# A change to a kernel

A Trainium2 kernel in raw Bass. Each change is traced through the code before it is run; then its result is given, and at the end why.

## The inputs

The reference program's inputs, by name, type and shape:

~~~text
x: float32 [4, 256, 256]
ctx_1024: float32 [4, 256, 128]
g_xattn: float32 [1]
g_ffn: float32 [1]
L0_xattn_in_proj_w: float32 [256, 128]
L0_xattn_conv_w: float32 [256, 4]
L0_xattn_conv_b: float32 [256]
L0_xattn_x_proj_w: float32 [40, 256]
L0_xattn_dt_proj_w: float32 [256, 8]
L0_xattn_dt_proj_b: float32 [256]
L0_xattn_A_log: float32 [256, 16]
L0_xattn_D: float32 [256]
L0_ffn_w_gate: float32 [1024, 256]
L0_ffn_w_up: float32 [1024, 256]
L0_ffn_w_down: float32 [256, 1024]
~~~

## The kernel

This version passes the check below. Parts that the changes do not touch are left out, as marked.

~~~python
import math
from contextlib import ExitStack
import concourse.bass as bass
from concourse import mybir
F32 = mybir.dt.float32
BF16 = mybir.dt.bfloat16
ALU = mybir.AluOpType
ACT = mybir.ActivationFunctionType
AX = mybir.AxisListType
P = 128
B, L, E = 4, 256, 256
DM, DS, DR, DC = 128, 16, 8, 4
I = 1024
HALF = E // P
LC = L // P
NI = I // P
NB = 2
STEPS = DS // NB
DVE_DRIVES = 2
AHEAD = 4
RING = 4
STATES = 3
# ... lines 23 to 29 left out
class Chain:
    def __init__(self, sem, per_batch):
        self.sem, self.per_batch = sem, per_batch
    def begin(self, eng, batch):
        self.eng, self.base, self.count = eng, batch * self.per_batch, 0
        return self
    def __call__(self, ins):
        self.count += 1
        ins.then_inc(self.sem, 1)
        self.eng.wait_ge(self.sem, self.base + self.count)
    def end(self):
        assert self.count == self.per_batch, (self.count, self.per_batch)
def gated_ssm_ffn(nc, x, ctx_1024, g_xattn, g_ffn, in_proj_w, conv_w, conv_b, x_proj_w, dt_proj_w, dt_proj_b,
                  A_log, D, w_gate, w_up, w_down, ident, hadamard, out):
    stack = ExitStack()
    with stack:
        def sb(name, shape, dt=F32):
            return stack.enter_context(nc.sbuf_tensor(name, shape, dt))
        def sem(name):
            return stack.enter_context(nc.semaphore(name))
# ... lines 50 to 52 left out
        id32 = sb("id32", [P, P])
# ... lines 54 to 60 left out
        xpwT = sb("xpwT", [P, HALF, DT0 + DR])
# ... lines 62 to 68 left out
        aneg = sb("aneg", [P, HALF, DS])
# ... lines 70 to 83 left out
        szT = sb("szT", [P, LC, E])
        conv = sb("conv", [P, HALF, L])
        u = sb("u", [P, 3, HALF, L])
        bc3 = sb("bc3", [3 * 2 * DS, B, L], BF16)
        high = sb("high", [2 * 2 * DS, L], BF16)
        rest = sb("rest", [2 * 2 * DS, L])
# ... lines 90 to 93 left out
        spr = sb("spr", [P, HALF, L])
        spm = spa
# ... lines 96 to 104 stand in the diff
        st2 = sb("st2", [P, LC, 6])
        mv2 = sb("mv2", [P, LC, 2])
# ... lines 107 to 112 left out
        xn = sb("xn", [P, LC, E])
# ... lines 114 to 118 left out
        q = sb("q", [P, LC, E], BF16)
        qT = sb("qT", [P, HALF, L], BF16)
        wnat = sb("wnat", [P, 3, 2 * I])
# ... lines 122 to 127 stand in the diff
        wdn = sb("wdn", [P, 1])
        inter = wnat[:, 0].rearrange("p (t n) -> p t n", t=LC)
# ... lines 130 to 138 left out
        ot = sb("ot", [P, LC, E])
        BC, GP, UP = (stack.enter_context(nc.psum_tensor(n, [P, 2 * 512], F32)) for n in ("BC", "GP", "UP"))
        PB, PC = BC[:, 0:512], BC[:, 512:1024]
        PY = stack.enter_context(nc.psum_tensor("PY", [P, 512], F32))
        yg = PY[:].rearrange("p (c e) -> p c e", c=LC)
        X = stack.enter_context(nc.psum_tensor("X", [P, 512], F32))[:]
        bank4, bank5 = GP[:, 0:512], GP[:, 512:1024]
# ... lines 146 to 150 left out
        ld_consts, ld_ctx0, ld_inw, ld_taps, ld_small, ld_ctx, ld_x, ld_had, ld_gate = (
            sem(n) for n in ("ld_consts", "ld_ctx0", "ld_inw", "ld_taps", "ld_small", "ld_ctx", "ld_x", "ld_had",
                             "ld_gate"))
        ld_conv, ld_w = sem("ld_conv"), [sem(f"ld_w{i}") for i in range(3)]
        zeroed, consts, decay_zeroed = sem("zeroed"), sem("consts"), sem("decay_zeroed")
        pe_setup, act_setup, dve_setup = sem("pe_setup"), sem("act_setup"), sem("dve_setup")
        act_gate, dve_aneg, dve_consts = sem("act_gate"), sem("dve_aneg"), sem("dve_consts")
        dve_stat1, act_r1, dve_r1 = sem("dve_stat1"), sem("act_r1"), sem("dve_r1")
        wabs_done, pe_wsum, dve_winv, pool_wt, dve_wq, pe_wT, dve_wT = (
            sem(n) for n in ("wabs_done", "pe_wsum", "dve_winv", "pool_wt", "dve_wq", "pe_wT", "dve_wT"))
        act_tap, dve_conv, dve_drive = sem("act_tap"), sem("dve_conv"), sem("dve_drive")
        had_built, dve_fold, pool_fold_last = sem("had_built"), sem("dve_fold"), sem("pool_fold_last")
        pe_B, act_B, act_decay, pool_drive, dve_scan, pe_C, dve_prod, pe_acc = (
            sem(n) for n in ("pe_B", "act_B", "act_decay", "pool_drive", "dve_scan", "pe_C", "dve_prod", "pe_acc"))
        pe_xin, dve_inwk, act_conv, act_u, pe_xdbl, dve_split, act_dtlo, pe_draw = (
            sem(n) for n in ("pe_xin", "dve_inwk", "act_conv", "act_u", "pe_xdbl", "dve_split", "act_dtlo", "pe_draw"))
        act_spread, act_sp, delta_ready, du_ready, pool_zn, act_sz, pe_szT, act_szT, pe_y, dve_x2 = (
# ... lines 168 to 173 stand in the diff
            sem(n) for n in ("dve_stat2", "act_r2", "dve_q", "pe_qT", "dve_qT", "pe_gate", "pe_up", "act_sg", "dve_mul"))
        pool_fold, pe_tp, act_tp, pe_h, dve_sc, act_tq, dve_q2, pe_q2T, dve_q2T, pe_dn, dve_out = (
            sem(n) for n in ("pool_fold", "pe_tp", "act_tp", "pe_h", "dve_sc", "act_tq", "dve_q2", "pe_q2T", "dve_q2T",
                             "pe_dn", "dve_out"))
        stored = [sem(f"stored_{t}") for t in range(LC)]
        pool_front_link = Chain(sem("pool_front_link"), 4)
        dve_front_link = Chain(sem("dve_front_link"), 3)
        dve_once = sem("dve_once")
        act_r2_link = Chain(sem("act_r2_link"), 1)
        act_sp_link = Chain(sem("act_sp_link"), 1)
        pool_stage = sem("pool_stage")
        dve_split_link = Chain(sem("dve_split_link"), 1)
        dve_gs, dve_dq = sem("dve_gs"), sem("dve_dq")
        dve_ln_link = Chain(sem("dve_ln_link"), 6)
        dve_sc_link = Chain(sem("dve_sc_link"), 2)
# ... lines 189 to 194 stand in the diff
            return BC if (f, t) in ((B - 2, 1), (B - 1, 0)) else UP
        def q2_bank(f, t):
            return (bank4 if t == 0 else X) if f < B - 2 else (X if (f, t) == (B - 1, 1) else PY[:])
        def down_bank(f, t):
            return bank5 if f < B - 2 and t == 0 else q2_bank(f, t)
        def drives_before(m):
# ... lines 201 to 207 stand in the diff
            if part == 0:
                eng.wait_ge(act_sp, n + 1)
                link(ops.tensor_scalar(spm[:], spe[:], 1.0, 1.0, ALU.mult, ALU.add))
                link(ops.tensor_scalar(spm[:], spm[:], 1.0, -1.0, ALU.mult, ALU.add))
                link(ops.tensor_tensor(spm[:], spm[:], spe[:], ALU.subtract))
            if part == 1:
                eng.wait_ge(act_decay, STEPS * (n - 1))
                link(ops.tensor_tensor(spl[:], spl[:], spm[:], ALU.subtract))
                ops.tensor_tensor(delta[:, n % 2], spl[:], spr[:], ALU.add).then_inc(delta_ready, 1)
            if part == 2:
                du_of(n, eng, ops)
                link.end()
        def fold_last(t, eng, ops, cols, done):
            eng.wait_ge(dve_mul, LC * (B - 1) + t + 1)
            for i in range(FOLDS):
# ... lines 223 to 225 left out
                ops.tensor_tensor(dst[:, :, 0], src[:, :, 0], src[:, :, 1], ALU.add)
                ops.tensor_tensor(dst[:, :, 1], src[:, :, 0], src[:, :, 1], ALU.subtract).then_inc(done, 1)
                if i + 1 < FOLDS:
                    eng.wait_ge(done, FOLDS * t + i + 1)
        @block.sync
        def _(sp):
# ... lines 232 to 249 left out
            for b in range(B):
                for t in range(LC):
                    sp.wait_ge(dve_out, LC * b + t + 1)
# ... lines 253 to 256 left out
        def _(pe):
# ... lines 258 to 267 left out
            def setup_weights():
                pe.wait_ge(ld_small, 16 * 2)
                for h in range(HALF):
                    last = nc.tensor.transpose(PY[:, P * h:P * h + DR + 2 * DS], xpw[:, P * h:P * (h + 1)],
                                               id32[0:DR + 2 * DS, 0:DR + 2 * DS])
                last.then_inc(pe_setup, 1)
                for h in range(HALF):
                    last = nc.tensor.transpose(PB[0:DT0 + DR, P * h:P * (h + 1)], dtw[:, h], id32[:])
                last.then_inc(pe_setup, 1)
                pe.wait_ge(dve_inwk, 2)
                for k in range(DC):
                    for h in range(HALF):
                        last = nc.tensor.transpose(UP[:, E * k + P * h:E * k + P * (h + 1)], inwk[:, k, h], id32[:])
                last.then_inc(pe_setup, 1)
            def first_in_proj():
                pe.wait_ge(dve_setup, 2)
                for h in range(HALF):
                    last = nc.tensor.matmul(bank4[:, L * h:L * (h + 1)], inw0T[:, P * h:P * (h + 1)], ctxT[:, 0, :],
                                            start=True, stop=True)
                last.then_inc(pe_xin, 1)
            def setup_late():
                pe.wait_ge(ld_ctx, 16)
                pe.wait_ge(act_setup, 1)
                for b in range(1, B):
                    for c in range(LC):
                        at = (b - 1) * L + P * c
# ... lines 294 to 310 stand in the diff
                pe.wait_ge(act_high0, b + 1)
                if m >= 1:
# ... lines 313 to 315 left out
                for n in range(NB):
                    last = nc.tensor.matmul(PC[:, L * n:L * (n + 1)], row_pick(DS + NB * j + n), bc3[:, b, :],
                                            start=True, stop=True)
                last.then_inc(pe_C, 1)
            def row_pick(r):
                return sel[:, r:r + 1].to_broadcast([3 * 2 * DS, P])
            def accumulate(g):
                b, j = divmod(g, STEPS)
# ... lines 324 to 326 left out
                for h in range(HALF):
                    for n in range(NB):
                        for c in range(LC):
                            last = nc.tensor.matmul(PY[:, E * c + P * h:E * c + P * (h + 1)],
                                                    prod[:, g % RING, h, n, P * c:P * (c + 1)], id32[:],
# ... lines 332 to 334 left out
                if j == STEPS - 1:
                    pe.wait_ge(pool_diag, 1)
                    for h in range(HALF):
                        for c in range(LC):
                            last = nc.tensor.matmul(PY[:, E * c + P * h:E * c + P * (h + 1)],
# ... lines 340 to 343 left out
            def in_proj(n, halves=range(HALF)):
                if n == 1:
                    pe.wait_ge(act_setup, 4)
                    pe.wait_ge(dve_split, n)
# ... lines 348 to 354 stand in the diff
                    for d in range(DC):
                        last = nc.tensor.matmul(front_bank(n)[:, L * h + d:L * (h + 1)],
                                                inwT[:, DC - 1 - d, P * h:P * (h + 1)], ctxT[:, n, 0:L - d],
                                                start=(d == 0), stop=(d == DC - 1))
                if h == HALF - 1:
                    last.then_inc(pe_xin, 1)
            def x_dbl(n):
                pe.wait_ge(act_u, n + 1)
                if n == 0:
# ... lines 364 to 374 stand in the diff
                if n == 0:
                    pe.wait_ge(act_setup, 2)
# ... lines 377 to 382 stand in the diff
                last.then_inc(pe_draw, 1)
            def gate_T(k):
                pe.wait_ge(act_sz, k + 1)
                if k >= 1 and k + 1 < B:
                    pe.wait_ge(act_spread, k + 2)
                if k + 1 == B:
                    pe.wait_ge(dve_out, LC * (k - 2))
                for h in range(HALF):
                    for c in range(LC):
                        last = nc.tensor.transpose((bank5 if k == 0 else X)[:, E * c + P * h:E * c + P * (h + 1)],
                                                   sz[:, h, P * c:P * (c + 1)], id32[:])
                last.then_inc(pe_szT, 1)
            def tokens_T(f):
                pe.wait_ge(dve_q, f + 1)
                if f + 1 < B:
                    pe.wait_ge(act_szT, f + 2)
                else:
                    pe.wait_ge(dve_out, LC * (f - 1))
                for c in range(LC):
                    for h in range(HALF):
                        last = nc.tensor.transpose(X.bitcast(BF16)[:, L * h + P * c:L * h + P * (c + 1)],
                                                   q[:, c, P * h:P * (h + 1)], id16[:])
                last.then_inc(pe_qT, 1)
            def gate(f, t):
                pe.wait_ge(dve_qT, f + 1)
                if f == 0 and t == 0:
                    pe.wait_ge(dve_wT, 6)
                    pe.wait_ge(act_spread, 2)
                    pe.wait_ge(act_szT, 1)
                elif t == 0 and f < B - 1:
                    pe.wait_ge(dve_out, LC * (f - 1) + 1)
# ... lines 414 to 417 left out
                elif f == B - 1:
# ... lines 419 to 430 left out
            def inter_T(f, t):
# ... lines 432 to 439 left out
                for a in range(NI):
                    last = nc.tensor.transpose(GP[:, P * a:P * (a + 1)], src[:, t, P * a:P * (a + 1)], id32[:])
                last.then_inc(pe_tp, 1)
            def hadamard_mm(f, t):
                pe.wait_ge(act_tp, LC * f + t + 1)
# ... lines 445 to 451 stand in the diff
                elif f == B - 1:
                    pe.wait_ge(dve_mul, LC * f + 2)
                elif t == 0:
# ... lines 455 to 458 left out
                for a in range(NI):
                    if f < B - 1:
                        last = nc.tensor.matmul(dst[:, E * (a // 2):E * (a // 2 + 1)], hT[:, t, a, :],
                                                had2[:, a % 2].rearrange("p i c -> p (i c)"),
                                                start=(a % 2 == 0), stop=(a % 2 == 1))
                    else:
                        last = nc.tensor.matmul(dst[:, P * a:P * (a + 1)], hT[:, t, a, :], had2[:, 0, 0],
                                                start=True, stop=True)
                last.then_inc(pe_h, 1)
            def q2_T(f, t):
                pe.wait_ge(dve_q2, LC * f + t + 1)
                if f < B - 2 and t == 0:
# ... lines 471 to 478 stand in the diff
                    pe.wait_ge(dve_out, LC * f + t)
                else:
                    pe.wait_ge(dve_qT, B)
# ... lines 482 to 485 left out
            def down(f, t):
                pe.wait_ge(dve_q2T, LC * f + t + 1)
                for a in range(NI):
                    last = nc.tensor.matmul(down_bank(f, t)[:, 0:E], q2T[:, t, a, :], wdT[:, a, :],
                                            start=(a == 0), stop=(a == NI - 1))
                last.then_inc(pe_dn, 1)
# ... lines 492 to 495 left out
            def weight_T(i):
                m, part = divmod(i, 2)
                pe.wait_ge(dve_wq, m + 1)
                if i == 0:
                    pe.wait_ge(dve_winv, 1)
                if i >= 2:
                    pe.wait_ge(dve_wT, i - 1)
                bk = (bank7 if i % 2 == 0 else bank6).bitcast(BF16)
                for k in range(8):
                    if m < 2:
                        blk = wq[:, m].rearrange("p (a h c) -> p h a c", a=NI, h=HALF)[:, part, k, :]
                    else:
                        a, oh = 4 * part + k // 2, k % 2
                        blk = wq[:, m].rearrange("p (o a c) -> p o a c", o=HALF, a=NI)[:, oh, a, :]
                    last = nc.tensor.transpose(bk[:, P * k:P * (k + 1)], blk, id16[:])
                last.then_inc(pe_wT, 1)
# ... lines 512 to 515 left out
            x_dbl(0)
            dt_proj(0)
# ... lines 518 to 529 stand in the diff
                for s in range(STEPS):
                    g = STEPS * k + s
                    if s == 2:
                        if old:
# ... lines 534 to 555 stand in the diff
                            gate_T(0)
                        if k >= 1:
                            gate_T(k)
                    if s == 2:
                        if old:
# ... lines 561 to 580 stand in the diff
                        if old:
                            down(p, 0)
# ... lines 583 to 605 stand in the diff
            hadamard_mm(p, 0)
            inter_T(p, 1)
            tokens_T(f)
# ... lines 609 to 614 left out
            down(p, 0)
# ... lines 616 to 619 left out
            down(p, 1)
# ... lines 621 to 623 left out
            down(f, 0)
            down(f, 1)
        @block.scalar
        def _(act):
            def setup_loads():
                act.dma_start(id32[:], ident).then_inc(ld_consts, 16)
                act.dma_start(cw[:], conv_w.rearrange("(h p) k -> p h k", p=P)).then_inc(ld_taps, 16)
                act.dma_start(gates[:, 0:1], g_xattn.partition_broadcast(P)).then_inc(ld_gate, 16)
                act.dma_start(gates[:, 1:2], g_ffn.partition_broadcast(P)).then_inc(ld_gate, 16)
# ... lines 633 to 653 stand in the diff
                for h in range(HALF):
                    last = nc.scalar.activation(conv[:, h, :], X[:, L * h:L * (h + 1)], ACT.Identity, bias=cb[:, h:h + 1])
                last.then_inc(act_conv, 1)
            def silu_u(n):
                if n == 1:
                    act.wait_ge(pe_xin, n + 1)
                    for h in range(HALF):
                        last = nc.scalar.activation(u[:, n, h], bank4[:, L * h:L * (h + 1)], ACT.Silu, bias=cb[:, h:h + 1])
                    last.then_inc(act_u, 1)
                else:
                    act.wait_ge(act_conv, n - 1)
                    if n >= 3:
                        act.wait_ge(du_ready, n - 2)
# ... lines 667 to 673 left out
            def high_pieces(n):
                act.wait_ge(pe_xdbl, n + 1)
                if n >= 1:
                    act.wait_ge(dve_split, n)
                nc.scalar.copy(high[:], front_bank(n)[0:2 * 2 * DS, 0:L]).then_inc(act_high, 1)
                nc.scalar.copy(bc3[4 * DS:6 * DS, n], front_bank(n)[4 * DS:6 * DS, 0:L]).then_inc(act_high0, 1)
            def dt_rows(n):
                act.wait_ge(pe_xdbl, n + 1)
                nc.scalar.copy(dtlo[DT0:DT0 + DR, :], front_bank(n)[DT0:DT0 + DR, 0:L]).then_inc(act_dtlo, 1)
            def softplus(n):
                link = act_sp_link.begin(act, n)
                act.wait_ge(pe_draw, n + 1)
                if n >= 1:
                    act.wait_ge(delta_ready, n)
                for h in range(HALF):
                    v = dt_bank(n)[:, L * h:L * (h + 1)]
                    nc.scalar.activation(spr[:, h], v, ACT.Relu, bias=dtb[:, h:h + 1])
                    last = nc.scalar.activation(spa[:, h], v, ACT.Abs, bias=dtb[:, h:h + 1])
                last.then_inc(act_spread, 1)
                act.wait_ge(act_spread, n + 1)
                link(nc.scalar.activation(spe[:], spa[:], ACT.Exp, bias=zero_c[:], scale=-1.0))
                nc.scalar.activation(spl[:], spe[:], ACT.Ln, bias=one_c[:]).then_inc(act_sp, 1)
                link.end()
# ... lines 697 to 723 left out
            def inter_out(f, t):
                act.wait_ge(pe_tp, LC * f + t + 1)
                nc.scalar.copy(hT[:, t].rearrange("p a c -> p (a c)"), GP[:]).then_inc(act_tp, 1)
# ... lines 727 to 742 left out
            for h in range(HALF):
                last = nc.scalar.activation(conv[:, h], bank4[:, L * h:L * (h + 1)], ACT.Identity, bias=cb[:, h:h + 1],
# ... lines 745 to 748 left out
            nc.scalar.copy(xpwT[:, :, 0:DT0].rearrange("p h (i k) -> p h i k", i=3),
                           xp[:, :, DR:DR + 2 * DS].unsqueeze(2).to_broadcast([P, HALF, 3, 2 * DS]))
            nc.scalar.copy(xpwT[:, :, DT0:DT0 + DR], xp[:, :, 0:DR]).then_inc(act_setup, 1)
            act.wait_ge(pe_setup, 4)
            nc.scalar.copy(dtwT[DT0:DT0 + DR, :], PB[DT0:DT0 + DR, 0:E]).then_inc(act_setup, 1)
            act.wait_ge(ld_gate, 16 * 3)
            nc.scalar.activation(tg[:], gates[:], ACT.Tanh, bias=zero_c[:]).then_inc(act_gate, 1)
            act.wait_ge(dve_conv, 2 * (DC - 1))
            nc.scalar.activation(u[:, 0], conv[:], ACT.Silu, bias=zero_c[:]).then_inc(act_u, 1)
# ... lines 758 to 763 stand in the diff
            softplus(0)
            copy_B(0)
            act.wait_ge(pe_setup, 6)
            nc.scalar.copy(ctxT[:, 1:3], PC.rearrange("p (b l) -> p b l", b=2))
            nc.scalar.copy(ctxT[:, 3], PY[:, 0:L]).then_inc(act_setup, 1)
            act.wait_ge(dve_stat1, 1)
            nc.scalar.activation(ln1[:], mv1[:, :, 1], ACT.Ln, bias=eps_c[:]).then_inc(act_r1, 1)
            act.wait_ge(act_r1, 1)
            nc.scalar.activation(r1[:], ln1[:], ACT.Exp, bias=zero_c[:], scale=-0.5).then_inc(act_r1, 1)
# ... lines 773 to 780 stand in the diff
                old, new, front = p >= 0, f >= 0, n < B
                for s in range(STEPS):
                    g = STEPS * k + s
                    if s == 0:
                        if new:
# ... lines 786 to 791 stand in the diff
                    if s == 2:
                        if k == 0:
                            dt_rows(1)
                            gate_out(0)
                        if new:
                            scale_tokens(f)
# ... lines 798 to 808 stand in the diff
                            for_silu()
# ... lines 810 to 815 stand in the diff
                            inter_out(p, 1)
                        if k >= 1:
                            gate_out(k)
                    if s == 3:
                        if k == 0:
                            softplus(1)
# ... lines 822 to 827 stand in the diff
                            silu_gate(f, 0)
                            silu_gate(f, 1)
                        if front:
# ... lines 831 to 834 left out
                    if s == 5:
                        if front:
                            dt_rows(n)
# ... lines 838 to 845 stand in the diff
            second_norm(f)
            scale_tokens(f)
# ... lines 848 to 855 left out
            quant_down(f, 1)
        @block.gpsimd
# ... lines 858 to 871 stand in the diff
                if n >= 1:
                    pool.wait_ge(act_sz, n)
                for h in range(HALF):
                    i = HALF * n + h
                    last = nc.gpsimd.tensor_scalar(zn[:, h], xs[:, n, h], r1[:, i:i + 1], mr1[:, i:i + 1],
                                                   ALU.mult, ALU.add)
                last.then_inc(pool_zn, 1)
            def fold_tile(f, t, stage):
# ... lines 880 to 886 left out
                nc.gpsimd.tensor_tensor(dst[:, :, 0, :], src[:, :, 0, :], src[:, :, 1, :], ALU.add)
                nc.gpsimd.tensor_tensor(dst[:, :, 1, :], src[:, :, 0, :], src[:, :, 1, :], ALU.subtract).then_inc(done, 1)
            def weight_scale(m):
                pool.wait_ge(dve_winv, 1)
                pool.wait_ge(ld_w[m], 16)
                nc.gpsimd.tensor_scalar(wnat[:, m], wnat[:, m], winv[:, m:m + 1], MAGIC, ALU.mult, ALU.add
                                        ).then_inc(pool_wt, 1)
            def build_hadamard():
# ... lines 895 to 897 left out
                nc.gpsimd.tensor_copy(v[:, 0:3], had[:].unsqueeze(1).to_broadcast([P, 3, P]))
                nc.gpsimd.tensor_scalar(v[:, 3], had[:], -1.0, 1.0, ALU.mult, ALU.mult).then_inc(had_built, 1)
# ... lines 900 to 915 left out
            for k in range(B):
                p, f, n = k - 2, k - 1, k + 2
                old, new, front = p >= 0, f >= 0, n < B
                for s in range(STEPS):
# ... lines 920 to 945 left out
                    if s == 4:
                        if new:
# ... lines 948 to 950 left out
                    if s == 5:
                        if new:
# ... lines 953 to 955 left out
                    if s == 7:
                        if new:
# ... lines 958 to 962 left out
        def _(dve):
# ... lines 964 to 967 left out
                dve.wait_ge(dve_once, once[0])
            def newton(link, r, v, tmp):
# ... lines 970 to 986 stand in the diff
                        if d == 1:
# ... lines 988 to 990 left out
                        nc.vector.scalar_tensor_tensor(out=conv[:, h, d:L], in0=bank4[:, L * h:L * (h + 1) - d],
                                                       scalar=cw[:, h, DC - 1 - d:DC - d], in1=conv[:, h, d:L],
                                                       op0=ALU.mult, op1=ALU.add).then_inc(dve_conv, 1)
            def delta_on_vector(n):
                link = dve_front_link.begin(dve, n)
                dve.wait_ge(act_sp, n + 1)
                link(nc.vector.tensor_scalar(spm[:], spe[:], 1.0, None, ALU.add))
                link(nc.vector.scalar_tensor_tensor(out=spm[:], in0=spm[:], scalar=-1.0, in1=spe[:],
                                                    op0=ALU.add, op1=ALU.subtract))
                link(nc.vector.tensor_tensor(spl[:], spl[:], spm[:], ALU.subtract))
                nc.vector.tensor_tensor(delta[:, n], spl[:], spr[:], ALU.add).then_inc(delta_ready, 1)
                du_of(n, dve, nc.vector)
                link.end()
            def first_drive(m):
                dve.wait_ge(act_B, m + 1)
                dve.wait_ge(du_ready, 1)
                for h in range(HALF):
                    last = nc.vector.tensor_tensor(drive[:, m, h], du[:, 0, h, :].unsqueeze(1).to_broadcast([P, NB, L]),
# ... lines 1009 to 1015 stand in the diff
                nc.vector.tensor_tensor(
                    prod[:, g % RING].rearrange("p h n l -> p h (n l)"),
                    state[:, g % STATES].rearrange("p h n l -> p h (n l)"),
                    PC.unsqueeze(1).to_broadcast([P, HALF, NB * L]), ALU.mult).then_inc(dve_prod, 1)
            def split(n):
                link = dve_split_link.begin(dve, n)
                k = 2 * DS
                dve.wait_ge(act_high, n + 1)
                src = front_bank(n)
                nc.vector.tensor_tensor(bc3[0:2 * k, n], src[0:2 * k, 0:L], high[:], ALU.subtract)
                link(nc.vector.tensor_tensor(rest[k:2 * k], src[k:2 * k, 0:L], high[k:2 * k], ALU.subtract))
                nc.vector.tensor_tensor(bc3[k:2 * k, n], rest[k:2 * k], bc3[k:2 * k, n], ALU.subtract
                                        ).then_inc(dve_split, 1)
                link.end()
            def residual(f):
                dve.wait_ge(pe_y, f + 1)
                dve.wait_ge(act_szT, f + 1)
                nc.vector.tensor_tensor(yg, yg, szT[:], ALU.mult).then_inc(dve_yg, 1)
                dve.wait_ge(dve_yg, f + 1)
                nc.vector.tensor_tensor(x2[:, f % 2], yg, xs[:, f], ALU.add).then_inc(dve_x2, 1)
# ... lines 1036 to 1076 left out
            def tokens_out(f):
                dve.wait_ge(pe_qT, f + 1)
                nc.vector.tensor_scalar(qT[:], X.bitcast(BF16)[:, 0:HALF * L].rearrange("p (h l) -> p h l", h=HALF),
                                        -QB, None, ALU.max).then_inc(dve_qT, 1)
            def gate_times_up(f, t):
# ... lines 1082 to 1084 left out
                nc.vector.scalar_tensor_tensor(out=inter[:, t], in0=(GP, UP)[t][:], scalar=us[:, t:t + 1], in1=sg[:, t],
                                               op0=ALU.mult, op1=ALU.mult).then_inc(dve_mul, 1)
            def absmax2(f, t):
# ... lines 1088 to 1093 left out
                nc.vector.tensor_scalar(dq2[:, t:t + 1], a, wdn[:], None, ALU.mult).then_inc(dve_dq, 1)
# ... lines 1095 to 1102 left out
            def result(f, t):
# ... lines 1104 to 1107 left out
                nc.vector.scalar_tensor_tensor(out=ot[:, t], in0=down_bank(f, t)[:, 0:E], scalar=dq2[:, t:t + 1],
                                               in1=x2[:, f % 2, t], op0=ALU.mult, op1=ALU.add).then_inc(dve_out, 1)
# ... lines 1110 to 1127 left out
            def first_norm():
# ... lines 1129 to 1138 left out
                link_once(nc.vector.tensor_scalar(ve1, mv1[:, :, 1], LN_EPS, None, ALU.add))
            dve.wait_ge(ld_consts, 16)
            nc.vector.tensor_copy(id16[:], id32[:])
            for i in range(3):
                k = slice(2 * DS * i, 2 * DS * (i + 1))
                last = nc.vector.tensor_copy(sel[k, :], id32[k, k])
            last.then_inc(dve_consts, 1)
            dve.wait_ge(pe_setup, 1)
            nc.vector.tensor_copy(ctxT[:, 0], bank4[:, 0:L]).then_inc(dve_setup, 1)
            dve.wait_ge(pe_setup, 2)
            nc.vector.tensor_copy(inw0T, bank5[:, 0:E]).then_inc(dve_setup, 1)
            dve.wait_ge(ld_inw, 16)
            dve.wait_ge(ld_taps, 16)
            for k in range(DC):
                for h in range(HALF):
                    last = nc.vector.tensor_scalar(inwk[:, k, h], inw[:, h], cw[:, h, k:k + 1], None, ALU.mult)
# ... lines 1155 to 1159 left out
            dve.wait_ge(act_gate, 2)
            nc.vector.tensor_scalar(aneg[:], aneg[:], -1.0, None, ALU.mult).then_inc(dve_aneg, 1)
# ... lines 1162 to 1168 stand in the diff
            nc.vector.scalar_tensor_tensor(out=mr1[:], in0=mean1, scalar=-1.0, in1=r1[:],
                                           op0=ALU.mult, op1=ALU.mult).then_inc(dve_r1, 1)
            weight_abs(1)
            for k in range(B):
                p, f, n = k - 2, k - 1, k + 2
                old, new, front = p >= 0, f >= 0, n < B
                for s in range(STEPS):
                    g = STEPS * k + s
                    if s == 1:
                        if new:
                            stats2(f, dve_ln_link.begin(dve, f))
                    if s == 3:
# ... lines 1181 to 1193 stand in the diff
                    if s == 1:
                        if new:
                            second_rstd(f, dve_ln_link)
                    if s == 2:
                        if old:
                            round_down(p, 0)
                        if new:
                            token_scale(f, dve_ln_link)
                    if s == 3:
                        if k == 0:
                            weight_means()
                        if new:
                            round_tokens(f)
                        if old:
                            q2_out(p, 0)
                            absmax2(p, 1)
                    if s == 4:
                        if old:
                            result(p, 0)
# ... lines 1213 to 1219 stand in the diff
                            gate_times_up(f, 0)
                    if s == 7:
                        if k == 0:
                            weight_out(3)
                        if old:
                            result(p, 1)
                        if new:
# ... lines 1227 to 1233 stand in the diff
                        if k == 0:
                            weight_abs(2)
                    if s == 1:
                        if old:
                            absmax2(p, 0)
                    if s == 3:
                        if new:
# ... lines 1241 to 1304 left out
~~~

## The check

Each version is built for the chip and then run in the instruction-level simulator with its race detector on. The run must end, and the outputs must be finite and agree with the reference within bounds. A version can fail by a data race, a semaphore race, a deadlock, NaN or inf, wrong values, a read of memory that it has not written, or a refusal by the build. The simulator fills memory that was never written with NaN and refuses most reads of bytes that still belong to an earlier tile.

## Change 1, to the kernel above

~~~diff
--- before.py
+++ after.py
@@ -96,9 +96,11 @@
         delta = sb("delta", [P, 2, HALF, L])
         du = sb("du", [P, 2, HALF, L])
         diag = sb("diag", [P, HALF, P])
-        Bs = sb("Bs", [P, RING, NB, L])
+        Bs = sb("Bs", [P, DVE_DRIVES, NB, L])
+        BT = sb("BT", [P, 2, LC, DS])
+        duT = sb("duT", [P, 2, LC, E])
+        driveT = sb("driveT", [P, RING, LC, NB, E])
         decay = sb("decay", [P, RING, HALF, NB, L])
-        drive = sb("drive", [P, RING, HALF, NB, L])
         state = sb("state", [P, STATES, HALF, NB, L])
         prod = sb("prod", [P, RING, HALF, NB, L])
         x2 = sb("x2", [P, 2, LC, E])
@@ -122,6 +124,7 @@
         wq = sb("wq", [P, 3, 2 * I], BF16)
         wT = sb("wT", [P, 3, 2 * I], BF16)
         hT = sb("hT", [P, LC, NI, P])
+        drive = hT.rearrange("p t a c -> p (t a c)").rearrange("p (m h n l) -> p m h n l", m=DVE_DRIVES, h=HALF, n=NB)
         wsum = sb("wsum", [P, 3])
         wmean = sb("wmean", [P, 3])
         winv = sb("winv", [P, 3])
@@ -168,6 +171,8 @@
             sem(n) for n in ("act_spread", "act_sp", "delta_ready", "du_ready", "pool_zn", "act_sz", "pe_szT", "act_szT",
                              "pe_y", "dve_x2"))
         dve_yg = sem("dve_yg")
+        pe_drive, act_BT, pe_duT, act_duT = (
+            sem(n) for n in ("pe_drive", "act_BT", "pe_duT", "act_duT"))
         act_high, act_high0, pool_diag = sem("act_high"), sem("act_high0"), sem("pool_diag")
         dve_r2, act_xn, dve_ainv, act_xr = (sem(n) for n in ("dve_r2", "act_xn", "dve_ainv", "act_xr"))
         dve_stat2, act_r2, dve_q, pe_qT, dve_qT, pe_gate, pe_up, act_sg, dve_mul = (
@@ -189,6 +194,10 @@
         block = stack.enter_context(nc.Block())
         def front_bank(n):
             return bank4 if n < 2 else X
+        def BT_part(n):
+            return front_bank(n)[:, L:L + LC * DS]
+        def duT_bank(n):
+            return bank4 if n == 1 else X
         def dt_bank(n):
             return bank5 if n == 0 else front_bank(n)
         def transform_bank(f, t):
@@ -201,7 +210,7 @@
             return m - DVE_DRIVES
         def du_of(n, eng, ops):
             if n >= 2:
-                eng.wait_ge(pool_drive, drives_before(STEPS * (n - 1)))
+                eng.wait_ge(pe_duT, n - 1)
             eng.wait_ge(delta_ready, n + 1)
             ops.tensor_tensor(du[:, n % 2], delta[:, n % 2], u[:, n % 3], ALU.mult).then_inc(du_ready, 1)
         def softplus_tail(n, eng, ops, link, part):
@@ -294,17 +303,40 @@
                         last = nc.tensor.transpose((PC if at < 512 else PY)[:, at % 512:at % 512 + P], ctxs[:, b, c], id32[:])
                 last.then_inc(pe_setup, 1)
             def B_rows(m):
-                b, j = divmod(m, STEPS)
-                pe.wait_ge(dve_split, b + 1)
-                pe.wait_ge(act_high0, b + 1)
+                pe.wait_ge(dve_split, 1)
+                pe.wait_ge(act_high0, 1)
                 if m >= 1:
                     pe.wait_ge(act_B, m)
                 else:
                     pe.wait_ge(act_setup, 2)
                 for n in range(NB):
-                    last = nc.tensor.matmul(PB[:, L * n:L * (n + 1)], row_pick(NB * j + n), bc3[:, b, :],
+                    last = nc.tensor.matmul(PB[:, L * n:L * (n + 1)], row_pick(NB * m + n), bc3[:, 0, :],
                                             start=True, stop=True)
                 last.then_inc(pe_B, 1)
+            def drive_rows(m, h):
+                pe.wait_ge(pool_drive, drives_before(m + 1))
+                if m > DVE_DRIVES or h > 0:
+                    pe.wait_ge(dve_scan, HALF * m + h)
+                else:
+                    pe.wait_ge(act_B, DVE_DRIVES)
+                for n in range(NB):
+                    for c in range(LC):
+                        last = nc.tensor.transpose(PB[:, L * n + P * c:L * n + P * (c + 1)],
+                                                   driveT[:, m % RING, c, n, P * h:P * (h + 1)], id32[:])
+                last.then_inc(pe_drive, 1)
+            def du_T(n):
+                pe.wait_ge(du_ready, n + 1)
+                if n == 1:
+                    pe.wait_ge(act_spread, 2)
+                elif n == 2:
+                    pe.wait_ge(act_conv, 2)
+                elif n == 3:
+                    pe.wait_ge(dve_qT, 2)
+                for h in range(HALF):
+                    for c in range(LC):
+                        last = nc.tensor.transpose(duT_bank(n)[:, E * c + P * h:E * c + P * (h + 1)],
+                                                   du[:, n % 2, h, P * c:P * (c + 1)], id32[:])
+                last.then_inc(pe_duT, 1)
             def C_rows(m):
                 b, j = divmod(m, STEPS)
                 pe.wait_ge(dve_split, b + 1)
@@ -348,7 +380,7 @@
                     pe.wait_ge(act_high0, n)
                     pe.wait_ge(act_dtlo, n)
                 elif n == 2:
-                    pass
+                    pe.wait_ge(act_duT, 1)
                 else:
                     pe.wait_ge(dve_qT, n - 2)
                 for h in halves:
@@ -364,11 +396,15 @@
                     pe.wait_ge(act_setup, 1)
                 if n >= 2:
                     pe.wait_ge(act_conv, n - 1)
-                if n >= 4:
-                    pe.wait_ge(dve_out, LC * (n - 3))
+                if n == 3:
+                    pe.wait_ge(act_duT, n)
                 for h in range(HALF):
                     last = nc.tensor.matmul(front_bank(n)[0:DT0 + DR, 0:L], xpwT[:, h, :], u[:, n % 3, h, :],
                                             start=(h == 0), stop=(h == HALF - 1))
+                for c in range(LC):
+                    for h in range(HALF):
+                        last = nc.tensor.matmul(BT_part(n)[:, DS * c:DS * (c + 1)], u[:, n % 3, h, P * c:P * (c + 1)],
+                                                xpwT[:, h, 0:DS], start=(h == 0), stop=(h == HALF - 1))
                 last.then_inc(pe_xdbl, 1)
             def dt_proj(n):
                 pe.wait_ge(act_dtlo, n + 1)
@@ -377,6 +413,7 @@
                 else:
                     pe.wait_ge(dve_split, n + 1)
                     pe.wait_ge(act_high0, n + 1)
+                    pe.wait_ge(act_BT, n + 1)
                 for h in range(HALF):
                     last = nc.tensor.matmul(dt_bank(n)[:, L * h:L * (h + 1)], dtwT[DT0:DT0 + DR, P * h:P * (h + 1)],
                                             dtlo[DT0:DT0 + DR, :], start=True, stop=True)
@@ -445,7 +482,7 @@
                 if f == t == 0:
                     pe.wait_ge(had_built, 1)
                 if (f, t) == (B - 2, 1):
-                    pe.wait_ge(act_B, B * STEPS)
+                    pe.wait_ge(dve_scan, HALF * B * STEPS)
                     pe.wait_ge(dve_prod, B * STEPS)
                 elif (f, t) == (B - 1, 0):
                     pe.wait_ge(act_tq, LC * f)
@@ -471,8 +508,8 @@
                     pe.wait_ge(act_tp, LC * f + 2)
                 elif f < B - 2:
                     pe.wait_ge(dve_qT, f + 2)
-                    if f + 4 < B:
-                        pe.wait_ge(act_conv, f + 3)
+                    if f == 0:
+                        pe.wait_ge(act_duT, 4)
                 elif (f, t) == (B - 2, 0):
                     pe.wait_ge(dve_x2, B)
                 elif (f, t) != (B - 1, 1):
@@ -518,12 +555,9 @@
             B_rows(0)
             setup_late()
             B_rows(1)
-            in_proj(1, [0])
-            B_rows(2)
-            in_proj(1, [1])
+            du_T(0)
             C_rows(0)
-            for m in range(3, AHEAD):
-                B_rows(m)
+            in_proj(1)
             for k in range(B):
                 p, f, n = k - 2, k - 1, k + 2
                 old, new, front = p >= 0, f >= 0, n < B
@@ -534,22 +568,14 @@
                             inter_T(p, 1)
                         if k == 0:
                             weight_sum()
-                    if s == 3:
-                        if new:
-                            tokens_T(f)
                     if s == 5:
                         if new:
                             gate(f, 1)
                     if s == 6:
-                        if k == 0:
-                            weight_T(4)
                         if old:
                             down(p, 1)
-                    if s == 7:
-                        if k == 0:
-                            weight_T(5)
-                    if g + AHEAD < B * STEPS:
-                        B_rows(g + AHEAD)
+                    if DVE_DRIVES <= g + 1 < B * STEPS:
+                        drive_rows(g + 1, 1)
                     if s == 1:
                         if k == 0:
                             x_dbl(1)
@@ -561,20 +587,26 @@
                             q2_T(p, 0)
                             hadamard_mm(p, 1)
                     if s == 4:
+                        if 1 <= k < B - 1:
+                            du_T(k + 1)
                         if new:
                             gate(f, 0)
                     if s == 5:
+                        if k == 0:
+                            du_T(1)
                         if new:
                             up(f, 0)
-                        if k == 0:
-                            weight_T(2)
                     if s == 6:
                         if new:
                             up(f, 1)
                     if g + 1 < B * STEPS:
                         C_rows(g + 1)
                     accumulate(g)
+                    if DVE_DRIVES <= g + 2 < B * STEPS:
+                        drive_rows(g + 2, 0)
                     if s == 0:
+                        if 1 <= k < B - 1:
+                            dt_proj(k + 1)
                         if old:
                             hadamard_mm(p, 0)
                     if s == 2:
@@ -583,23 +615,28 @@
                         if k == 0:
                             dt_proj(1)
                     if s == 3:
+                        if new:
+                            tokens_T(f)
                         if front:
                             in_proj(n)
+                    if s == 4:
                         if k == 0:
                             weight_T(0)
-                    if s == 4:
-                        if k == 0:
                             weight_T(1)
                         if old:
                             q2_T(p, 1)
                     if s == 5:
                         if k == 0:
+                            weight_T(2)
                             weight_T(3)
                         if front:
                             x_dbl(n)
+                    if s == 6:
+                        if k == 0:
+                            weight_T(4)
                     if s == 7:
-                        if front:
-                            dt_proj(n)
+                        if k == 0:
+                            weight_T(5)
                         if new:
                             inter_T(f, 0)
             p, f = B - 2, B - 1
@@ -633,21 +670,27 @@
                 act.dma_start(alog[:], A_log.rearrange("(h p) n -> p h n", p=P)).then_inc(ld_gate, 16)
             def copy_B(m):
                 act.wait_ge(pe_B, m + 1)
-                if RING <= m < RING + DVE_DRIVES:
-                    act.wait_ge(dve_drive, m - RING + 1)
-                elif m >= RING:
-                    act.wait_ge(pool_drive, drives_before(m - RING + 1))
-                nc.scalar.copy(Bs[:, m % RING], PB.rearrange("p (n l) -> p n l", n=NB)).then_inc(act_B, 1)
+                nc.scalar.copy(Bs[:, m], PB.rearrange("p (n l) -> p n l", n=NB)).then_inc(act_B, 1)
             def decays(m):
                 b, j = divmod(m, STEPS)
                 act.wait_ge(delta_ready, b + 1)
                 if m >= RING:
-                    act.wait_ge(dve_scan, m - RING + 1)
+                    act.wait_ge(dve_scan, HALF * (m - RING + 1))
                 for h in range(HALF):
                     for n in range(NB):
                         last = nc.scalar.activation(decay[:, m % RING, h, n, 1:L], delta[:, b % 2, h, 1:L], ACT.Exp,
                                                     bias=zero_c[:], scale=aneg[:, h, NB * j + n:NB * j + n + 1])
                 last.then_inc(act_decay, 1)
+            def copy_BT(n):
+                act.wait_ge(pe_xdbl, n + 1)
+                if n >= 2:
+                    act.wait_ge(pool_drive, drives_before(STEPS * (n - 1)))
+                nc.scalar.copy(BT[:, n % 2], BT_part(n).rearrange("p (c k) -> p c k", c=LC)).then_inc(act_BT, 1)
+            def copy_duT(n):
+                act.wait_ge(pe_duT, n + 1)
+                if n >= 2:
+                    act.wait_ge(pool_drive, drives_before(STEPS * (n - 1)))
+                nc.scalar.copy(duT[:, n % 2], duT_bank(n).rearrange("p (c e) -> p c e", c=LC)).then_inc(act_duT, 1)
             def conv_out(n):
                 act.wait_ge(pe_xin, n + 1)
                 act.wait_ge(act_u, n)
@@ -758,6 +801,7 @@
             for_exp()
             nc.scalar.activation(aneg[:], alog[:], ACT.Exp, bias=zero_c[:]).then_inc(act_gate, 1)
             dt_rows(0)
+            copy_BT(0)
             high_pieces(0)
             act.wait_ge(pe_setup, 5)
             nc.scalar.copy(inwT[:].rearrange("p k e -> p (k e)"), UP[:]).then_inc(act_setup, 1)
@@ -773,8 +817,9 @@
             act.wait_ge(dve_aneg, 1)
             act.wait_ge(decay_zeroed, 1)
             decays(0)
+            copy_B(1)
+            copy_duT(0)
             for m in range(1, AHEAD):
-                copy_B(m)
                 decays(m)
             for k in range(B):
                 p, f, n = k - 2, k - 1, k + 2
@@ -786,6 +831,7 @@
                             rstd2(f)
                     if s == 1:
                         if k == 0:
+                            copy_BT(1)
                             high_pieces(1)
                         if new:
                             second_norm(f)
@@ -798,11 +844,14 @@
                     if s == 3:
                         if old:
                             quant_down(p, 1)
+                    if s == 6:
+                        if k == 0:
+                            copy_duT(1)
                     if s == 7:
                         if front:
+                            copy_BT(n)
                             high_pieces(n)
                     if g + AHEAD < B * STEPS:
-                        copy_B(g + AHEAD)
                         decays(g + AHEAD)
                     if s == 0:
                         if k == 0:
@@ -810,6 +859,9 @@
                             silu_u(1)
                             silu_z(0)
                             for_exp()
+                    if s == 0:
+                        if 1 <= k < B - 1:
+                            softplus(k + 1)
                     if s == 1:
                         if old:
                             quant_down(p, 0)
@@ -822,6 +874,8 @@
                         if front:
                             conv_out(n)
                     if s == 4:
+                        if 1 <= k < B - 1:
+                            copy_duT(k + 1)
                         if new or k + 1 < B:
                             for_silu()
                         if new:
@@ -838,8 +892,6 @@
                     if s == 7:
                         if new:
                             inter_out(f, 0)
-                        if front:
-                            softplus(n)
             p, f = B - 2, B - 1
             rstd2(f)
             for_silu()
@@ -858,14 +910,14 @@
         def _(pool):
             def drives(m):
                 b, j = divmod(m, STEPS)
-                pool.wait_ge(act_B, m + 1)
-                pool.wait_ge(du_ready, b + 1)
-                if m >= RING:
-                    pool.wait_ge(dve_scan, m - RING + 1)
-                for h in range(HALF):
-                    last = nc.gpsimd.tensor_tensor(
-                        drive[:, m % RING, h], du[:, b % 2, h, :].unsqueeze(1).to_broadcast([P, NB, L]),
-                        Bs[:, m % RING], ALU.mult)
+                pool.wait_ge(act_BT, b + 1)
+                pool.wait_ge(act_duT, b + 1)
+                if m >= RING + DVE_DRIVES:
+                    pool.wait_ge(pe_drive, HALF * drives_before(m - RING + 1))
+                for c in range(LC):
+                    for n in range(NB):
+                        last = nc.gpsimd.tensor_scalar(driveT[:, m % RING, c, n], duT[:, b % 2, c],
+                                                       BT[:, b % 2, c, NB * j + n:NB * j + n + 1], 1.0, ALU.mult, ALU.mult)
                 last.then_inc(pool_drive, 1)
             def norm_z(n):
                 pool.wait_ge(dve_r1, 1)
@@ -970,17 +1022,19 @@
                 link(nc.vector.scalar_tensor_tensor(out=tmp, in0=r, scalar=-0.5, in1=v, op0=ALU.mult, op1=ALU.mult))
                 link(nc.vector.tensor_tensor(tmp, tmp, r, ALU.mult))
                 return nc.vector.scalar_tensor_tensor(out=r, in0=tmp, scalar=1.5, in1=r, op0=ALU.add, op1=ALU.mult)
-            def scan(g):
+            def scan(g, h):
                 dve.wait_ge(act_decay, g + 1)
                 if g < DVE_DRIVES:
                     dve.wait_ge(dve_drive, g + 1)
+                    force = drive[:, g, h].rearrange("p n l -> p (n l)")
                 else:
-                    dve.wait_ge(pool_drive, drives_before(g + 1))
+                    dve.wait_ge(pe_drive, HALF * drives_before(g) + h + 1)
+                    force = PB
                 if g >= STATES:
                     dve.wait_ge(dve_prod, g - STATES + 1)
                 nc.vector.tensor_tensor_scan(
-                    state[:, g % STATES].rearrange("p h n l -> p (h n l)"), decay[:, g % RING].rearrange("p h n l -> p (h n l)"),
-                    drive[:, g % RING].rearrange("p h n l -> p (h n l)"), 0.0, ALU.mult, ALU.add).then_inc(dve_scan, 1)
+                    state[:, g % STATES, h].rearrange("p n l -> p (n l)"), decay[:, g % RING, h].rearrange("p n l -> p (n l)"),
+                    force, 0.0, ALU.mult, ALU.add).then_inc(dve_scan, 1)
             def first_conv():
                 for d in range(1, DC):
                     for h in range(HALF):
@@ -1009,7 +1063,7 @@
                                                    Bs[:, m], ALU.mult)
                 last.then_inc(dve_drive, 1)
             def times_C(g):
-                dve.wait_ge(dve_scan, g + 1)
+                dve.wait_ge(dve_scan, HALF * (g + 1))
                 dve.wait_ge(pe_C, g + 1)
                 if g >= RING:
                     dve.wait_ge(pe_acc, g - RING + 1)
@@ -1162,7 +1216,8 @@
             first_norm()
             delta_on_vector(0)
             first_drive(0)
-            scan(0)
+            scan(0, 0)
+            scan(0, 1)
             first_drive(1)
             dve.wait_ge(act_r1, 2)
             link_once(newton(link_once, r1[:], ve1, nt1))
@@ -1181,13 +1236,18 @@
                         if k == 0:
                             split(1)
                     if s == 4:
+                        if k == 0:
+                            delta_on_vector(1)
                         if old:
                             round_down(p, 1)
                     if s == 6:
                         if old:
                             q2_out(p, 1)
                     if g + 1 < B * STEPS:
-                        scan(g + 1)
+                        scan(g + 1, 0)
+                    times_C(g)
+                    if g + 1 < B * STEPS:
+                        scan(g + 1, 1)
                     if s == 0:
                         if 1 <= k < B - 1:
                             split(k + 1)
@@ -1213,7 +1273,6 @@
                     if s == 5:
                         if k == 0:
                             weight_out(0)
-                            delta_on_vector(1)
                             weight_round(1)
                     if s == 6:
                         if new:
@@ -1227,7 +1286,6 @@
                             gate_times_up(f, 1)
                         if k == 0:
                             weight_out(5)
-                    times_C(g)
                     if s == 0:
                         if new:
                             residual(f)
~~~

### Trace

1. Hunks in order.
- SBUF: `Bs` goes from 4 to 2 slots. `BT`, `duT` and `driveT` are added, and `drive` becomes a view of `hT`.
- Semaphores `pe_drive, act_BT, pe_duT, act_duT` are added, with helpers `BT_part` and `duT_bank`. `du_of` waits on `pe_duT`.
- PE: `B_rows` serves only batch 0. `drive_rows` (PB) and `du_T` (X, bank4) are added. `x_dbl` gains B-transposed matmuls. Waits change in `in_proj`, `dt_proj`, `hadamard_mm` and `q2_T`, and `weight_T`, `tokens_T` and `dt_proj` move.
- ACT: `copy_B` runs only for m=0,1. `copy_BT` and `copy_duT` are added, and `softplus(2)` and `softplus(3)` move to s=0 of the next batch.
- Pool: `drives` becomes `tensor_scalar` in token layout.
- DVE: `scan` splits per half with `force` from PB. `delta_on_vector(1)` moves to s=4, and `times_C(g)` sits between the two halves.

2. Space: `Bs` −4096 B, `BT` +256, `duT` +4096, `driveT` +16384, `drive` −16384. The net is +256 B per partition, so it is negligible. The view: `hT` has 2·8·128 = 2048 elements and `drive` 2·2·2·256 = 2048. It fits exactly.

3. Does the alias collide? `first_drive(0/1)` writes `hT` bytes, and `scan(0,·)`, `scan(1,·)` read them. The first printed `hT` write is `inter_out(0,0)` at k=1, s=7. By then ACT has passed `dve_scan >= HALF*(m-RING+1)` for m=15, that is 24, well beyond scan(1,1)=4. Closed.

4. Layout. `x_dbl` computes u-slice[e,l].T @ `xpwT[:, h, 0:DS]`, whose columns are the first 16 B columns, giving [l,16] at columns 256+16c. `BT_part` spans 256..287 and reads (c k). `du_T` gives [l, e] at E·c+P·h, matching `(c e)`. Pool forms duT·BT[..., 2j+n]·1.0, with one [P,1] pointer and one immediate, all in SBUF. `drive_rows` transposes [l,e-half] to PB[:, L·n+P·c], matching the `(n l)` of decay and state. The new accumulation groups share a bank with the first x_dbl group but run after it, and each runs h=0 then h=1 without interleaving. The Trainium skill says `start` clears bits, not data, so finished columns survive. Values match, in fp32.

5. PB protocol. PE emits (2,0) at g=0, (2,1),(3,0) at g=1, then (m,1) at g=m−1 and (m,0) at g=m−2. Scan waits `HALF*drives_before(g)+h+1`: (2,0)→1, (2,1)→2, (17,0)→31, (31,1)→60. The last total is 30·2=60, so counts agree. Overwrite: (m,1) waits `dve_scan` 2m+1, scan(m,0) finished; (m,0) waits 2m, scan(m−1,1) finished. (2,0) waits `act_B` 2, both B copies out of PB. The final reuse in `hadamard_mm(B-2,1)` waits 64. Closed.

6. `driveT` ring: m=6 reuses slot 2 and waits `pe_drive` 2, exactly (2,0),(2,1). m=31 waits 52, covering m=27. m=2..5 use empty slots. PE reads after `pool_drive` m−1, which is drives(m). Closed.

7. Scan legality and state: one PSUM tensor input (PB) beside SBUF decay is allowed. Splitting at h is safe if decay column 0 is zero, as `decay_zeroed` suggests; the old joined scan needed that same reset. State slot: scan(g+1,0) waits `dve_prod` g−1, so times_C(g−2) released the slot. `times_C` waits 2(g+1). `decays(m)` waits 2(m−3), both halves of m−4.

8. Does bank4 reuse lose a reader? `in_proj(1)` has no `act_BT` wait, but it waits `act_high0` 1, raised by an ACT copy behind `copy_BT(0)`. The skill gives ScalarE as strict FIFO, so the earlier read is finished. `du_T(1)` waits `act_spread` 2. Then `gate(0,0)` overwrites GP; it needs `dve_qT` 1, through `tokens_T(0)` with `act_szT` 2, an ACT instruction behind `copy_duT(1)`. Closed.

9. Bank X, batch by batch. `du_T(0)` is followed by `in_proj(2)`, which waits `act_duT` 1. At k=1: `dt_proj(2)` waits `act_BT` 3; `gate_T(1)` waits `act_spread` 3; `tokens_T(0)` waits `act_szT` 2; `in_proj(3)` waits `dve_qT` 1; `du_T(2)` waits `act_conv` 2; `x_dbl(3)` waits `act_duT` 3. At k=2: `du_T(3)` waits `dve_qT` 2, and `q2_T(0,1)` waits `act_duT` 4. Every owner is drained. Any setup use of X before `du_T(0)` would stand in omitted lines.

10. Double buffers: `copy_BT(2)` and `copy_duT(2)` wait `pool_drive` 6, drives(7) done; n=3 waits 14, drives(15) done. `du_of(2)` waits `pe_duT` 1. DVE's `first_drive` also reads du[:,0]; part 1 of the tail waits `act_decay` 8, and decays(7) follows `dve_scan` 8, so those reads precede the write. Closed.

11. Deadlock at start. PE: B_rows(0), setup_late, B_rows(1), du_T(0), C_rows(0), in_proj(1). ACT: copy_B(0), ctxT copy, decays(0), copy_B(1), copy_duT(0). DVE: delta(0), first_drive(0), scan(0,·), first_drive(1). Each wait points backward. In g=1: scan(2,0), times_C(1) (C_rows(1) came at g=0), then scan(2,1) after drive_rows(2,1). Good.

12. Batch 0, later. x_dbl(1) at s=1, copy_BT(1) and high_pieces(1), split(1) at DVE s=3 early, dt_proj(1) at PE s=2 late, softplus(1) at ACT s=3, delta(1) at DVE s=4 early. decays(8) at ACT g=4 then has `delta_ready` 2. du_T(1) comes at PE s=5, copy_duT(1) at ACT s=6.

13. Could Pool's wait for `act_duT` 2 in drives(8) close a loop? ACT's `dt_rows(2)` at s=5 precedes copy_duT(1) and needs x_dbl(2), which sits behind weight_T(2) and weight_T(3). Those need `dve_wq` 2, hence a second `pool_wt`, and `dve_wT` 2. The places of `weight_scale(1)` on Pool and `weight_out(1)` on DVE are in omitted lines. If Pool scaled weight 1 after drives(8), the loop would close; printed lines do not show that.

14. The other weight moves: weight_T(5) at s=7 late needs weight_out(3), in DVE s=7 after scan(8,1) and times_C(7); PE's drive_rows(8,1) precedes it. weight_out(5) then waits for PE work needing nothing later from DVE. Closed.

15. Middle: dt_proj(2) at PE k=1, s=0 late needs split(2), after scan(9,1) on DVE, fed by drive_rows(9,1) at PE g=8 early. drives(16) waits for copy_duT(2) at g=12; the unchanged Pool order had du_ready 3 before the old drives(16), so du_T(2) is fed. Tokens_T at s=3 late follows round_tokens, and gate at s=4 follows.

16. Weighing: no printed line gives a race, a bad operand or a wrong index. The riskiest new access is `scan` reading PB, closed by `pe_drive` and by `dve_scan, HALF * m + h`. The residual risk is the unseen `weight_scale`/`weight_out` order of step 13, a deadlock if wrong. The forecast is a pass.

Verdict before the run: it passes the check (chance of passing: 70 in 100).

### Result

The version deadlocked.

~~~text
DeadlockException: Deadlock detected!
simulate(): machine quiescent with 21 timeline(s) still parked — deadlock:
  Core 0: PE waits for DVE, DVE waits for PE.
  Core 0: PE is stuck at I-894 (Matmult, kernel.py:526): dve_q2T (Sem193) is 0 and must be >= 1. DVE I-2849 (TensorScalarPtr, kernel.py:1155) would add 1, but comes 3 instructions after I-2844, where DVE is stuck; 7 more instructions would add to it.
  Core 0: DVE is stuck at I-2844 (EventSemaphore, just before kernel.py:1035): pe_drive (Sem165) is 37 and must be >= 38. PE I-907 (Matmult, kernel.py:324) would add 1, but comes 12 instructions after
~~~

## Trying a fix

PE waits at line 526, the matmul of `down(0, 0)`, for `dve_q2T` 1. DVE waits before line 1035 for `pe_drive` 38, which is HALF*(20-2)+1+1, so it is in `scan(20, 1)`; the last clause about PE I-907 is cut. PE runs `down(p, 0)` late in k=2, s=2 (g=18), before `drive_rows(20, 1)` early in g=19. DVE raises `dve_q2T` in `q2_out(p, 0)` at s=3, after `scan(20, 1)`. The new `pe_drive` wait in `scan` closes this loop; the old scan waited on Pool. Step 15 did not test this pair. A repair must put `down(p, 0)` behind `drive_rows(20, 1)`. Moving `q2_out` forward would touch DVE's order of scans; PE's late s=3, ahead of `tokens_T`, keeps the order of these two helpers. No other printed pair shows the slip.

~~~diff
--- before.py
+++ after.py
@@ -611,9 +611,9 @@
                             hadamard_mm(p, 0)
                     if s == 2:
-                        if old:
-                            down(p, 0)
                         if k == 0:
                             dt_proj(1)
                     if s == 3:
+                        if old:
+                            down(p, 0)
                         if new:
                             tokens_T(f)
~~~

`scan(20, 1)` now has its 38th increment before PE waits for `q2_out(0, 0)`, and `result(p, 0)` at DVE s=4 comes after the move. `gate(f, 0)` still waits for `dve_out`, so bank5 keeps its owner, and the counts do not change. `down(p, 1)` at s=6 needs `q2_out(p, 1)`, which precedes the scans there. Waits in left-out lines, or a later race that the deadlock hid, remain the risk; a pass is more likely. Chance of passing: 80 in 100.

The patched version passed the check.

The run confirms that PE and DVE no longer wait for each other in k=2 or in k=3, where the same order of `down(p, 0)` and `q2_out(p, 0)` returns; the patched version was not run on a chip. The patch cures the fault and adds no wait. It gives up one slot of lead for `down(p, 0)`. The "must" above was too strong: another place to mend is `q2_out(p, 0)`, ahead of the scans in s=3, which would leave the scans in their order among themselves. That was not tried.

## Why change 1 failed

Each engine runs its queue in program order, so work that stands before a producer must not wait for work behind its consumer. That follows from the code's program order.

Before the change, the scan from step `DVE_DRIVES` on took its force from `drive`, written by Pool with B rows issued `AHEAD` steps early. `down(p, 0)` could then wait for DVE's s=3 work.

A chip would hang too (not run): the Trainium skill, in "Debugging Trainium Hangs", names unsatisfiable semaphore waits as a cause of hangs.

The trace in hindsight. Step 15 went wrong. It calls itself "Middle" but follows only `dt_proj(2)`, `drives(16)`, `tokens_T` and `gate`. No step laid the `if old:` work of PE against that of DVE once the scan depended on PE. Steps 11, 14 and 15 tested the new dependency only at g=1, g=7 and g=8, in trips k=0 and k=1, where `old` is false.

The printed code showed the loop: `down(p, 0)` under s=2 stands before the next slot's `drive_rows(g + 1, 1)`, `q2_out(p, 0)` under s=3 stands below `scan(g + 1, 1)`, and `down` itself prints `pe.wait_ge(dve_q2T, LC * f + t + 1)`. The line of `q2_out` that raises `dve_q2T` is left out; its name and the message's place for the increment, 3 instructions after the stop, bear it out.

Step 5's counts and emission slots were right, but it never asked what PE must pass before each emission. Step 13 placed the residual deadlock risk in the weight work of batch 0. The stop was elsewhere, and the patched version leaves that weight order unchanged. Step 16's pass therefore did not follow.

To carry over. When a change makes one engine's recurring step wait on another engine, lay both queues side by side for trips that together have every pipeline stage active. Check every older wait that stands before the new producer, whether it leads to the consumer's engine directly or through a third engine.
